# A change to a kernel

A Trainium2 kernel in raw Bass. Each change is traced through the code before it is run; then its result is given, and at the end why.

## The kernel

This version passes the check below. Parts that the changes do not touch are left out, as marked.

~~~python
from contextlib import ExitStack
import numpy as np
import concourse.bass as bass
from concourse import mybir
dt = mybir.dt
F32, F16, BF16, F8 = dt.float32, dt.float16, dt.bfloat16, dt.float8e4
I32, U16, U8 = dt.int32, dt.uint16, dt.uint8
ALU = mybir.AluOpType
ACT = mybir.ActivationFunctionType
AX = mybir.AxisListType
P = 128
BANK = 512
# ... lines 13 to 18 left out
EPS = 1e-5
FIXED = 4096.0
LT = 4
GATE_SCALE = 32.0
class Tally:
    def __init__(self, handle):
        self.handle, self.n = handle, 0
    def up(self):
        self.n += 1
        return 1
def build_program(nc, x, src, dst, et, g_w, g_ih, g_hh, g_bih, g_bhh, c_w0, c_b0, c_w1, c_b1,
                  r_w, r_self, m_win, m_bin, m_rw, m_rb, m_ww, m_wb, m_w1, m_b1, m_w2, m_b2,
                  m_cw, m_cb, m_wout, m_bout, out):
    N, D = x.shape
    E = src.shape[0]
    NT = -(-N // P)
    NP = NT * P
# ... lines 36 to 40 left out
    NC = NU * UW * WN
# ... lines 42 to 50 left out
    NCH = -(-NP // BANK)
    CUT = [P * (NT * k // NCH + (NT * k % NCH > 0)) for k in range(NCH + 1)]
    CH = [(a, min(b, N) - a) for a, b in zip(CUT, CUT[1:])]
# ... lines 54 to 62 left out
    NLAY, H = m_rw.shape[0], m_win.shape[1]
# ... lines 64 to 69 left out
    vec, act, pool, pe, sp = nc.vector, nc.scalar, nc.gpsimd, nc.tensor, nc.sync
    top = ExitStack()
    made = []
    def sem(name, ctx=top):
        return ctx.enter_context(nc.semaphore(name))
    def sbuf(ctx, name, shape, dtype):
        made.append(name)
        return ctx.enter_context(nc.sbuf_tensor(f"{name}_{len(made)}", shape, dtype))
# ... lines 78 to 81 left out
    def tiles_of(ch):
        return [(ch[0] // P + k, k) for k in range(-(-ch[1] // P))]
    def chunk_rows(ch):
        ts = tiles_of(ch)
        return P if len(ts) > 1 else rows_of(ts[0][0]), ts[0][0], len(ts)
    def chunk_of(i):
        return max(k for k in range(NCH) if CUT[k] <= i * P)
    def node_rows(ap):
        return ap[0:FULL, :].rearrange("(i p) f -> p i f", p=P), ap[FULL:N, :]
    steps = Tally(sem("dve_steps"))
    mark = {}
    def settle():
        vec.wait_ge(steps.handle, steps.n)
# ... lines 95 to 100 left out
    dinv_row = nc.dram_tensor("dinv_row", (N,), F32).ap()
# ... lines 102 to 104 left out
    bank = [psum[:, i * BANK:(i + 1) * BANK] for i in range(8)]
    A = sbuf(top, "counts", [P, NT, NC], F8)
# ... lines 107 to 110 left out
    xn = sbuf(top, "x_nodes", [P, NT, D], F32)
    ln_centered, ln_squared, ln_varied, ln_rooted = sem("ln_centered"), sem("ln_squared"), sem("ln_varied"), sem("ln_rooted")
    ln_scaled, ln_high, ln_low, rows_turned, rows_kept = sem("ln_scaled"), sem("ln_high"), sem("ln_low"), sem("rows_turned"), sem("rows_kept")
    ln_stages = {"n": 0, "split": 0, "rows": 0}
    class Norm:
        def __init__(self, ctx, hn, h16=None, residual=False, room=None):
            self.hn, self.h16, self.residual = hn, h16, residual
            if room is None:
                room = sbuf(ctx, "ln_sq", [P, 2 * LT * D], F32)[:]
            self.sq = [room[:, i * LT * D:(i + 1) * LT * D].rearrange("p (i f) -> p i f", f=D) for i in range(2)]
            self.st = sbuf(ctx, "ln_st", [P, 3, NT], F32)
            self.base, self.split = ln_stages["n"], ln_stages["split"]
            ln_stages["n"] += NGR
            ln_stages["split"] += NGR if h16 is not None else 0
# ... lines 125 to 130 left out
        def wide(self, g, k):
            s = GROUPS[g]
            return self.st[:, k, s, None].to_broadcast([P, s.stop - s.start, D])
        def dve(self, among=()):
            hn, st, h16 = self.hn, self.st, self.h16
            for x_ in range(NGR + 3):
# ... lines 137 to 151 left out
                if 0 <= x_ - 2 < NGR:
                    s = GROUPS[x_ - 2]
                    vec.wait_ge(ln_rooted, self.at(x_ - 2))
                    vec.reciprocal(st[:, 2, s], st[:, 2, s]).then_inc(steps.handle, steps.up())
                    settle()
                    vec.scalar_tensor_tensor(hn[:, s, :], hn[:, s, :], 0.0, self.wide(x_ - 2, 2), ALU.max, ALU.mult).then_inc(ln_scaled, 1)
                if 0 <= x_ - 3 < NGR:
                    g = x_ - 3
                    s = GROUPS[g]
                    if h16 is not None:
                        vec.wait_ge(ln_high, self.split_at(g))
                        vec.scalar_tensor_tensor(h16[:, 1, s, :], hn[:, s, :], FIXED, h16[:, 0, s, :], ALU.mult, ALU.subtract).then_inc(ln_low, 1)
                    if self.residual:
                        vec.wait_ge(ln_scaled, self.at(g))
                        vec.tensor_tensor(xn[:, s, :], xn[:, s, :], hn[:, s, :], ALU.add).then_inc(steps.handle, steps.up())
        def act(self, among=()):
            for x_ in range(NGR + 2):
                if x_ in among:
                    among[x_]()
                if x_ < NGR:
                    act.wait_ge(ln_centered, self.at(x_))
                    act.activation(self.square(x_), self.hn[:, GROUPS[x_], :], ACT.Square).then_inc(ln_squared, 1)
                if 0 <= x_ - 1 < NGR:
                    s = GROUPS[x_ - 1]
                    act.wait_ge(ln_varied, self.at(x_ - 1))
                    act.activation(self.st[:, 2, s], self.st[:, 1, s], ACT.Sqrt).then_inc(ln_rooted, 1)
                if 0 <= x_ - 2 < NGR and self.h16 is not None:
                    s = GROUPS[x_ - 2]
                    act.wait_ge(ln_scaled, self.at(x_ - 2))
                    act.activation(self.h16[:, 0, s, :], self.hn[:, s, :], ACT.Copy, scale=FIXED).then_inc(ln_high, 1)
        def pe_split(self, g):
            pe.wait_ge(ln_high, self.split_at(g))
            pe.wait_ge(ln_low, self.split_at(g))
    class Rows:
        def __init__(self, norm, ht):
            self.norm, self.ht, self.base = norm, ht, ln_stages["rows"]
            ln_stages["rows"] += NGR
        def last(self):
            return self.base + NGR
        def pe(self):
            for g, s in enumerate(GROUPS):
                pe.wait_ge(ln_scaled, self.norm.at(g))
                if g >= 2:
                    pe.wait_ge(rows_kept, self.base + g - 1)
                at = 0
                for i in range(s.start, s.stop):
                    r_ = rows_of(i)
                    m = pe.transpose(bank[6 + g % 2][:, at:at + r_], self.norm.hn[0:r_, i, :], ident[0:r_, 0:r_])
                    at += r_
                m.then_inc(rows_turned, 1)
        def act(self):
            for g, s in enumerate(GROUPS):
# ... lines 204 to 209 stand in the diff
        vec.tensor_scalar(work.bitcast(I32), work.bitcast(I32), 0x7F800000, None, ALU.bitwise_and).then_inc(steps.handle, steps.up())
        settle()
        vec.tensor_scalar(sc_.bitcast(I32), work.bitcast(I32), -1.0, float((127 + 14 + 127) << 23), ALU.mult, ALU.add).then_inc(steps.handle, steps.up())
        vec.tensor_scalar(inv_.bitcast(I32), work.bitcast(I32), float(14 << 23), None, ALU.subtract).then_inc(steps.handle, steps.up())
        settle()
    NL = g_w.shape[0]
    held = ExitStack()
    g_hn = sbuf(held, "g_hn", [P, NT, D], F32)
    g_h16 = sbuf(held, "g_h16", [P, 2, NT, D], F16)
    gfold = sbuf(held, "g_fold", [P, NL + 1, 3, D], F32)
# ... lines 220 to 222 left out
    early_room = xn[:].rearrange("p i f -> p (i f)").bitcast(F16)
    g_early = [early_room[:, 2 * BANK * k:2 * BANK * (k + 1)].rearrange("p (x n) -> p x n", x=2) for k in range(EARLY)]
    x_out, x_back = sem("x_out"), sem("x_back")
    AG_SCALE = GATE_SCALE / FIXED / COUNT_SCALE
    g_summed, g_summed_high, g_summed_low = (sem("g_" + n) for n in ("summed", "summed_high", "summed_low"))
# ... lines 228 to 233 left out
    with ExitStack() as c1:
# ... lines 235 to 244 left out
        with ExitStack() as c0:
# ... lines 246 to 262 left out
            norm = Norm(c0, g_hn, g_h16, residual=True)
# ... lines 264 to 521 left out
        for ci in range(EARLY):
# ... lines 523 to 534 left out
        def pe_counts():
# ... lines 536 to 554 left out
            for g in range(NG):
                q = g % 2
                ci, tiles = early_tiles(g)
# ... lines 558 to 631 left out
    deg_in, inv_out = sem("deg_in"), sem("inv_out")
    deg_rooted = sem("deg_rooted")
    class Degrees:
        def __init__(self, ctx):
            self.nd = sbuf(ctx, "nd", [EP, 3, N // EP], F32)
# ... lines 637 to 641 left out
        def act(self):
            act.wait_ge(steps.handle, mark["deg_more"])
            act.activation(self.nd[:, 1, :], self.nd[:, 1, :], ACT.Sqrt).then_inc(deg_rooted, 1)
        def dve(self):
            nd = self.nd
            vec.wait_ge(deg_in, 16)
            vec.tensor_scalar(nd[:, 1, :], nd[:, 0, :], 1.0, None, ALU.add).then_inc(steps.handle, steps.up())
            mark["deg_more"] = steps.n
            vec.tensor_scalar(nd[:, 2, :], nd[:, 0, :], 1.0, None, ALU.max).then_inc(steps.handle, steps.up())
            settle()
            vec.wait_ge(deg_rooted, 1)
            vec.reciprocal(nd[:, 1:3, :], nd[:, 1:3, :]).then_inc(steps.handle, steps.up())
            mark["inverses"] = steps.n
# ... lines 655 to 658 left out
    R = 4
# ... lines 660 to 662 left out
        j, i0, n_ = PIECES[n]
# ... lines 664 to 668 left out
    class Symmetric:
        def __init__(self, ctx):
            self.buf = [sbuf(ctx, f"sym_blocks{i}", [P, 2, SPAN * P], I32) for i in range(R)]
            self.pe_at = self.dve_at = 0
        def sp(self, among=()):
# ... lines 674 to 692 left out
        def pe_step(self, also=None):
# ... lines 694 to 696 left out
            k, bk = n % R, 6 + self.pe_at % 2
# ... lines 698 to 712 left out
        def dve_step(self):
# ... lines 714 to 716 left out
            k, bk = n % R, 6 + self.dve_at % 2
            vec.wait_ge(sym_turned, self.dve_at + 1)
            o = self.buf[k][:, :, b0 * P:(b0 + g) * P].bitcast(U16)
            t = bank[bk].rearrange("p (t x) -> p t x", t=2)[:, :, 0:g * P].bitcast(U16)
# ... lines 721 to 723 left out
        sem("g_" + n) for n in ("first_high", "first_low", "state_high", "state_low"))
    gate_max, gate_high = sem("gate_max"), sem("gate_high")
# ... lines 726 to 737 stand in the diff
            ht16 = g_hn[:].rearrange("p i f -> p (i f)").bitcast(F16)[:, 0:2 * N].rearrange("p (x n) -> p x n", x=2)
            rows = Rows(norm, ht)
            degrees = Degrees(c)
            ag16 = [sbuf(c, f"g_ag16{i}", [P, 2, BANK], F16) for i in range(2)]
# ... lines 742 to 747 stand in the diff
            def sp_gru():
                counts_out()
                degrees.sp()
                sym.sp(among={R + 2: sp_x_back})
# ... lines 752 to 757 left out
            def pe_gru():
                made = {"turned": 0}
                def other(bk):
                    if bk == BT and made["turned"]:
                        pe.wait_ge(g_low, made["turned"])
                def finish(l, ci):
                    pe.wait_ge(g_state, l * NCH + ci + 1)
                    sym.pe_bank_free(BT)
                    other(BT)
                    c_, cw = CH[ci]
                    pe_turn_to_nodes(BT, ht[:, c_:CUT[ci + 1]], CH[ci]).then_inc(g_turned, 1)
                    made["turned"] += 1
                def gate_b(l, ci):
                    n, q = l * NCH + ci, ci % 2
# ... lines 772 to 782 stand in the diff
                    m.then_inc(g_hidden, 1)
                def gate_c(l, ci):
                    n, q, cw = l * NCH + ci, ci % 2, CH[ci][1]
# ... lines 786 to 791 stand in the diff
                        m.then_inc(made_of, 1)
                def sum_tile(l, ci, i):
                    n, bk = l * NCH + ci, ci % 2
                    c_, cw = CH[ci]
                    if i == 0 and sums_before(n, ci) > 0:
                        pe.wait_ge(g_summed_low, sums_before(n, ci))
                    if l > 0 and i == tiles_of(CH[chunk_of(i)])[0][0]:
                        pe.wait_ge(g_low, (l - 1) * NCH + chunk_of(i) + 1)
                        pe.wait_ge(g_high, (l - 1) * NCH + chunk_of(i) + 1)
                    for part in range(2):
                        m = pe.matmul(bank[bk][:, 0:cw], h16[l % 2][:, part, i, :], A[:, i, c_:c_ + cw],
# ... lines 803 to 805 left out
                def sum_chunk(l, ci, gates_of=None):
                    for i in range(NT):
                        if l > 0 and ci == 0 and i == tiles_of(CH[LC - 1])[0][0]:
                            finish(l - 1, LC - 1)
                        if l > 0 and ci == 0 and i == tiles_of(CH[LC])[0][0]:
                            finish(l - 1, LC)
# ... lines 812 to 817 left out
                        for what in AMONG.get(i, ""):
                            if what == "S" and l > 0:
                                sym.pe_step(other)
                            if what == "b" and gates_of is not None:
                                gate_b(l, gates_of)
# ... lines 823 to 828 stand in the diff
                pe.wait_ge(rows_kept, rows.last())
                pe.wait_ge(gate_high, 1)
                pe.wait_ge(steps.handle, mark["gate_low"])
                sum_chunk(0, EARLY + 1, gates_of=0)
                for ci in range(1, NCH):
                    gate_b(0, ci)
                    for i, _ in tiles_of(CH[ci - 2]) if ci >= 2 else ():
                        sum_tile(1, 0, i)
                    sym.pe_step(other)
                    gate_c(0, ci)
                    finish(0, ci - 1)
                    sym.pe_step(other)
                for i, _ in tiles_of(CH[LC - 1]):
                    sum_tile(1, 0, i)
                finish(0, LC)
                for i, _ in tiles_of(CH[LC]):
                    sum_tile(1, 0, i)
                for l in range(1, NL):
# ... lines 847 to 862 stand in the diff
                    act.wait_ge(g_summed, n + 1)
                    if sums_before(n, ci) > 0:
                        act.wait_ge(g_input, sums_before(n, ci))
                    act.activation(ag16[q][:, 0, 0:cw], bank[q][:, 0:cw], ACT.Copy, scale=AG_SCALE).then_inc(g_summed_high, 1)
                def state_high(ci, made):
                    c_, cw = CH[ci]
                    act.activation(ht16[:, 0, c_:c_ + cw], ht[:, c_:c_ + cw], ACT.Copy, scale=GATE_SCALE).then_inc(made, 1)
                def gate_c(l, ci):
                    n, q, cw = l * NCH + ci, ci % 2, CH[ci][1]
                    act.wait_ge(g_reset, n + 1)
                    if before(n, ci) > 0:
                        act.wait_ge(g_state, before(n, ci))
                    act.activation(rr[q][:, 0:cw], bank[BR][:, 0:cw], ACT.Sigmoid, scale=unscale, bias=gb[:, 2, 0:1]).then_inc(g_reset_kept, 1)
                    act.wait_ge(g_update, n + 1)
                    act.activation(zz[q][:, 0:cw], bank[BZ][:, 0:cw], ACT.Sigmoid, scale=unscale, bias=gb[:, 2, 1:2]).then_inc(g_update_kept, 1)
                    act.wait_ge(g_gated_sum, n + 1)
                    act.activation(nn[q][:, 0:cw], tt[q][:, 0:cw], ACT.Tanh, scale=unscale, bias=gb[:, 0, 2:3]).then_inc(g_new, 1)
                def finish(l, ci):
                    if l == NL - 1:
                        return
                    n = l * NCH + ci
                    r_, i0, n_ = chunk_rows(CH[ci])
                    act.wait_ge(g_state, n + 1)
                    state_high(ci, g_state_high)
                    act.wait_ge(g_turned, n + 1)
                    act.activation(h16[(l + 1) % 2][0:r_, 0, i0:i0 + n_, :], bank[BT][0:r_, 0:n_ * P].rearrange("p (i f) -> p i f", f=D),
                                   ACT.Copy, scale=FIXED).then_inc(g_high, 1)
# ... lines 890 to 892 left out
                act.activation(gw16[:, 0], gfold[:], ACT.Copy, scale=gsc[:, 1:2]).then_inc(gate_high, 1)
                degrees.act()
                rows.act()
                gate_a(0, EARLY)
                act.wait_ge(rows_kept, rows.last())
                state_high(0, g_first_high)
                for ci in range(NCH):
                    if ci < LC:
                        state_high(ci + 1, g_first_high)
                    gate_c(0, ci)
                    if ci == 0:
                        gate_a(0, EARLY + 1)
                    if ci:
                        finish(0, ci - 1)
                finish(0, LC)
# ... lines 908 to 918 stand in the diff
                mark["gate_part_max"] = steps.n
                vec.wait_ge(gate_max, 1)
                vec.tensor_reduce(gsc[0:1, 0:1], bank[6][0:1, 0:P], axis=AX.X, op=ALU.max).then_inc(steps.handle, steps.up())
# ... lines 922 to 929 left out
                vec.scalar_tensor_tensor(gw16[:, 1], gfold[:], gsc[:, 1:2], gw16[:, 0], ALU.mult, ALU.subtract).then_inc(steps.handle, steps.up())
# ... lines 931 to 936 left out
                vec.memset(ht[:, N:NP], 0.0).then_inc(steps.handle, steps.up())
                vec.wait_ge(rows_kept, rows.last())
                def gate_a(l, ci):
                    n, q, cw = l * NCH + ci, ci % 2, CH[ci][1]
                    vec.wait_ge(g_summed_high, n + 1)
                    vec.scalar_tensor_tensor(ag16[q][:, 1, 0:cw], bank[q][:, 0:cw], AG_SCALE, ag16[q][:, 0, 0:cw], ALU.mult,
                                             ALU.subtract).then_inc(g_summed_low, 1)
                def first_low(ci):
                    vec.wait_ge(g_first_high, ci + 1)
                    state_low(ci, g_first_low)
                def state_low(ci, made):
# ... lines 948 to 963 stand in the diff
                    vec.wait_ge(g_update_kept, n + 1)
                    vec.tensor_tensor(t_, t_, z_, ALU.mult).then_inc(steps.handle, steps.up())
                    settle()
                    vec.tensor_tensor(h_, t_, n_, ALU.add).then_inc(g_state, 1)
                def finish(l, ci):
                    n = l * NCH + ci
                    r_, i0, n_ = chunk_rows(CH[ci])
                    s3 = bank[BT][0:r_, 0:n_ * P].rearrange("p (i f) -> p i f", f=D)
                    vec.wait_ge(g_turned, n + 1)
                    if l == NL - 1:
                        vec.wait_ge(x_back, 16)
                        o = xn[0:r_, i0:i0 + n_, :]
                        vec.tensor_tensor(o, o, s3, ALU.add).then_inc(g_low, 1)
                    else:
                        hi, lo = (h16[(l + 1) % 2][0:r_, part, i0:i0 + n_, :] for part in range(2))
                        vec.wait_ge(g_high, n + 1)
                        vec.scalar_tensor_tensor(lo, s3, FIXED, hi, ALU.mult, ALU.subtract).then_inc(g_low, 1)
                        vec.wait_ge(g_state_high, n + 1)
                        state_low(ci, g_state_low)
                def among(l, ci, gates_of=None):
                    for i in range(NT):
                        if l > 0 and ci == 0 and i == tiles_of(CH[LC - 1])[0][0]:
                            finish(l - 1, LC - 1)
                        if l > 0 and ci == 0 and i == tiles_of(CH[LC])[0][0]:
                            finish(l - 1, LC)
                        for what in AMONG.get(i, ""):
                            if what == "S":
                                sym.dve_step()
# ... lines 992 to 998 stand in the diff
                    if ci < LC:
# ... lines 1000 to 1054 stand in the diff
                    pe.wait_ge(c_again, ci + 1)
                    if ci >= 2:
                        pe.wait_ge(c_low, ci - 1)
                    pe_turn_to_nodes(6 + q, tt[q], CH[ci]).then_inc(c_turned, 1)
                def sum_chunk(second, ci):
                    bk = ci % 2
                    c_, cw = CH[ci]
                    if second and ci < 2:
                        pe.wait_ge(c_summed_kept, NCH - (NCH - 1 - ci) % 2)
                    elif ci >= 2:
                        pe.wait_ge(c_summed2_kept if second else c_summed_kept, ci - 1)
                    for i in range(NT):
                        if second:
                            if ci == 0:
                                for k in range(AHEAD, NCH):
                                    if i == tiles_of(CH[k - 1])[0][0]:
                                        again(k)
# ... lines 1072 to 1088 stand in the diff
                        pe.wait_ge(c_mixed_kept, ci - 1)
                    pe.matmul(bank[2 + q][:, 0:cw], w01[0][:], ag[q][:, 0:cw], start=True, stop=True).then_inc(c_mixed, 1)
                for ci in range(AHEAD):
                    again(ci)
                sum_chunk(True, 0)
                for ci in range(NCH):
                    if ci + 1 < NCH:
                        sum_chunk(True, ci + 1)
# ... lines 1097 to 1100 left out
                    pe.wait_ge(c_biased, ci + 1)
                    pe.wait_ge(c_added, ci - 1) if ci >= 2 else pe.wait_ge(c_low, NCH)
                    pe_turn_to_nodes(6 + q, oo[q], CH[ci]).then_inc(c_turned2, 1)
# ... lines 1104 to 1121 stand in the diff
                    act.activation(h16[0:r_, 0, i0:i0 + n_, :], bank[6 + ci % 2][0:r_, 0:n_ * P].rearrange("p (i f) -> p i f", f=D),
                                   ACT.Copy).then_inc(c_high, 1)
                for ci in range(NCH):
                    q, cw = ci % 2, CH[ci][1]
                    act.wait_ge(c_mixed2, ci + 1)
                    if ci >= 2:
# ... lines 1128 to 1135 stand in the diff
                    vec.tensor_tensor(y_, tt[ci % 2][:, 0:cw], dinv[:, c_:c_ + cw], ALU.mult).then_inc(c_scaled, 1)
                    vec.wait_ge(c_scaled, ci + 1)
                    vec.tensor_reduce(mx[:, ci:ci + 1], y_, axis=AX.X, op=ALU.max, apply_absolute_value=True).then_inc(steps.handle, steps.up())
                settle()
                vec.tensor_reduce(sc[:, 0:1], mx[:], axis=AX.X, op=ALU.max).then_inc(steps.handle, steps.up())
# ... lines 1141 to 1144 left out
                def scale_again(ci):
# ... lines 1146 to 1148 left out
                    vec.tensor_scalar(tt[ci % 2][:, 0:cw], yt[:, c_:c_ + cw], sc[:, 1:2], None, ALU.mult).then_inc(c_again, 1)
                for ci in range(AHEAD):
                    scale_again(ci)
                for ci in range(NCH):
# ... lines 1153 to 1155 left out
                    vec.tensor_tensor(lo, bank[6 + ci % 2][0:r_, 0:n_ * P].rearrange("p (i f) -> p i f", f=D), hi,
                                      ALU.subtract).then_inc(c_low, 1)
                    if ci + AHEAD < NCH:
                        scale_again(ci + AHEAD)
                for ci, (c_, cw) in enumerate(CH):
# ... lines 1161 to 1167 left out
                    vec.tensor_tensor(ag[q][:, 0:cw], ag[q][:, 0:cw], dinv[:, c_:c_ + cw], ALU.mult).then_inc(c_looped, 1)
# ... lines 1169 to 1179 left out
    r_masked, r_added, r_paired = (sem("r_" + n) for n in ("masked", "added", "paired"))
    r_summed, r_summed_kept, r_bytes, r_counted, r_counted_kept, r_inverse = (
        sem("r_" + n) for n in ("summed", "summed_kept", "bytes", "counted", "counted_kept", "inverse"))
    r_mixed, r_mixed_added, r_own, r_own_added = (sem("r_" + n) for n in ("mixed", "mixed_added", "own", "own_added"))
# ... lines 1184 to 1195 left out
    class Ready:
        def __init__(self, ctx):
            self.h2 = sbuf(ctx, "m_h", [P, NT, H], F32)
            self.hmax = sbuf(ctx, "m_hin", [P, -(-N // (BANK // 2))], F32)
            self.part = sbuf(ctx, "w_part", [P, 4, NLAY, 2], F32)
            self.wmax, self.wsc, self.winv, self.wwork = (sbuf(ctx, f"m_wmax{i}", [P, NM], F32) for i in range(4))
            self.b1 = sbuf(ctx, "m_b1", [P, NLAY, NSG * FB], F32)
            self.rw = sbuf(ctx, "m_rw", [P, NLAY, 2 * KB, NE + 1], F32)
            self.rb = sbuf(ctx, "m_rb", [P, NLAY, NE + 1], F32)
            self.wout = sbuf(ctx, "m_wo", [P, KB, D], F32)
            self.bout = sbuf(ctx, "m_bo", [P, D], F32)
            self.prio = sbuf(ctx, "m_prio", [P, NE], F32)
    def block_relations(ready):
# ... lines 1209 to 1211 left out
        UNITS = [(ch, h) for ch in CR for h in range(2)]
# ... lines 1213 to 1217 left out
        h2, part = ready.h2, ready.part
        with ExitStack() as c:
            hn = h2[:].rearrange("p i f -> p (i f)")[:, 0:NT * D].rearrange("p (i f) -> p i f", f=D)
# ... lines 1221 to 1226 left out
            h16 = sbuf(c, "r_h16", [P, 2, NT, D], F16)
            ht = sbuf(c, "r_ht", [P, N], F32)
# ... lines 1229 to 1236 left out
            norm = Norm(c, hn, h16, room=ags[:].rearrange("p k n -> p (k n)"))
# ... lines 1238 to 1273 left out
            def act_square(ci):
                n_ = input_tiles(ci)[1]
                act.wait_ge(steps.handle, mark["i_centered", ci])
                act.activation(i_sq[:, 0:n_, :], i_hn[:, 0:n_, :], ACT.Square).then_inc(i_normed, 1)
            def act_root(ci):
                n_ = input_tiles(ci)[1]
                act.wait_ge(steps.handle, mark["i_varied", ci])
                act.activation(i_st[:, 2, 0:n_], i_st[:, 1, 0:n_], ACT.Sqrt).then_inc(i_normed, 1)
# ... lines 1282 to 1285 left out
            def dve_input(ci, step):
                i0, n_ = input_tiles(ci)
                x_, hn_, st = xn[:, i0:i0 + n_, :], i_hn[:, 0:n_, :], i_st[:, :, 0:n_]
# ... lines 1289 to 1384 left out
            def pe_relations():
# ... lines 1386 to 1398 left out
                def unit_mixed(u, t):
                    ch, h = UNITS[u]
# ... lines 1401 to 1592 left out
    def block_experts(ready):
# ... lines 1594 to 1597 left out
        with ExitStack() as c:
# ... lines 1599 to 1609 left out
            with ExitStack() as c0:
                h16 = sbuf(c0, "m_h16", [P, 2, NT, H], F16)
# ... lines 1612 to 1687 left out
                def dve_layer(l):
# ... lines 1689 to 1736 left out
                    def route(ci):
# ... lines 1738 to 1748 left out
                        def wide(a):
                            return a[:, :, None].to_broadcast([R_, n_, NE])
# ... lines 1751 to 2091 left out
    def general_network():
# ... lines 2093 to 2104 left out
        def tiles(ci):
            return CG[ci][0] // P, CG[ci][1] // P
# ... lines 2107 to 2256 left out
        def normed(c, residual=False):
            hn = sbuf(c, "n_hn", [P, NT, D], F32)
            norm = Norm(c, hn, residual=residual)
# ... lines 2260 to 2264 left out
        def general_gru():
            with ExitStack() as c:
                hn = normed(c, residual=True)
                ht = sbuf(c, "n_ht", [P, NP], F32)
# ... lines 2269 to 2273 left out
                ag, mm, rr, zz, tt, nn = (sbuf(c, "n_" + n_, [P, BANK], F32) for n_ in ("ag", "mm", "rr", "zz", "tt", "nn"))
# ... lines 2275 to 2296 left out
                def pe_gates(l, c_, cw):
                    h_, m_ = ht[:, c_:c_ + cw], mm[:, 0:cw]
# ... lines 2299 to 2308 left out
                def dve_state(c_, cw):
                    h_, t_ = ht[:, c_:c_ + cw], tt[:, 0:cw]
# ... lines 2311 to 2316 left out
                NL = g_w.shape[0]
# ... lines 2318 to 2352 left out
        def general_gcn():
            with ExitStack() as c:
                hn = normed(c)
                dinv = by_node(c, "n_dinv", dinv_row)
# ... lines 2357 to 2359 left out
                ag, tt = (sbuf(c, "n_" + n_, [P, BANK], F32) for n_ in ("ag", "tt"))
# ... lines 2361 to 2397 left out
        def general_relations():
            with ExitStack() as c:
                hn = normed(c)
# ... lines 2401 to 2445 left out
        def general_experts():
            with ExitStack() as c:
# ... lines 2448 to 2464 left out
                with ExitStack() as c0:
                    hn = normed(c0)
# ... lines 2467 to 2643 left out
        def x_again():
            sp.wait_ge(x_out, 16)
            x_full, x_tail = node_rows(x)
            vec.memset(xn[:, NT - 1, :], 0.0).then_inc(steps.handle, steps.up())
            settle()
            barrier()
            fetch(xn[:, 0:NT - 1, :], x_full)
            fetch(xn[0:TAIL, NT - 1, :], x_tail)
# ... lines 2652 to 2658 left out
        general_relations()
        general_experts()
    def network():
# ... lines 2662 to 2669 stand in the diff
            block_experts(ready)
    ok = nc.values_load(flag[0:1, 0:1], min_val=0, max_val=1)
    steps_at_branch = steps.n
    ln_at_branch = dict(ln_stages)
    with nc.If(ok == 1):
        network()
    with nc.Else():
        steps.n = steps_at_branch
        ln_stages.update(ln_at_branch)
# ... lines 2679 to 2698 left out
~~~

## The check

Each version is built for the chip and then run in the instruction-level simulator with its race detector on. The run must end, and the outputs must be finite and agree with the reference within bounds. A version can fail by a data race, a semaphore race, a deadlock, NaN or inf, wrong values, a read of memory that it has not written, or a refusal by the build. The simulator fills memory that was never written with NaN and refuses most reads of bytes that still belong to an earlier tile. The race detector takes semaphore waits and drains, with what follows from them, as order. Queue order serves between TensorE's matmuls and transposes, except in the row-tile case below; on another engine it does not order a compute instruction's write after an earlier compute instruction's read, whatever the distance. It also counts as data races, when nothing orders them, two engines on one PSUM bank and 32-partition quadrant, reads included; two matmuls from different row tiles of one tiling mode into one bank and quadrant; and two Pool instructions in which different Q7 cores both read or both write the same 16 partitions, the cores being counted from each operand's start partition. A wait on an engine's compute instruction covers its earlier compute instructions. Most reads of SBUF or PSUM bytes last written under another tensor's name are refused, padding included.

## Change 1, to the kernel above

~~~diff
--- before.py
+++ after.py
@@ -204,6 +204,67 @@
                 n_ = min(s.stop * P, N) - s.start * P
                 act.wait_ge(rows_turned, self.base + g + 1)
                 act.activation(self.ht[:, s.start * P:s.start * P + n_], bank[6 + g % 2][:, 0:n_], ACT.Copy).then_inc(rows_kept, 1)
+    class ChunkNorm:
+        def __init__(self, ctx, h16):
+            self.h16 = h16
+            self.hn, self.sq = (sbuf(ctx, n_, [P, LT, D], F32) for n_ in ("ln_hn", "ln_sq"))
+            self.st = sbuf(ctx, "ln_st", [P, 3, LT], F32)
+            self.base, self.split = ln_stages["n"], ln_stages["split"]
+            ln_stages["n"] += NCH
+            ln_stages["split"] += NCH
+        def tiles(self, k):
+            i0, n_ = chunk_rows(CH[k])[1:]
+            return slice(i0, i0 + n_), n_
+        def wide(self, k, j):
+            n_ = self.tiles(k)[1]
+            return self.st[:, j, 0:n_, None].to_broadcast([P, n_, D])
+        def dve_center(self, k):
+            s, n_ = self.tiles(k)
+            m = self.st[:, 0, 0:n_]
+            vec.tensor_reduce(m, xn[:, s, :], axis=AX.X, op=ALU.add).then_inc(steps.handle, steps.up())
+            settle()
+            vec.tensor_scalar(m, m, 1.0 / D, None, ALU.mult).then_inc(steps.handle, steps.up())
+            settle()
+            vec.tensor_tensor(self.hn[:, 0:n_, :], xn[:, s, :], self.wide(k, 0), ALU.subtract).then_inc(ln_centered, 1)
+        def act_square(self, k):
+            n_ = self.tiles(k)[1]
+            act.wait_ge(ln_centered, self.base + k + 1)
+            act.activation(self.sq[:, 0:n_, :], self.hn[:, 0:n_, :], ACT.Square).then_inc(ln_squared, 1)
+        def dve_vary(self, k):
+            n_ = self.tiles(k)[1]
+            v = self.st[:, 1, 0:n_]
+            vec.wait_ge(ln_squared, self.base + k + 1)
+            vec.tensor_reduce(v, self.sq[:, 0:n_, :], axis=AX.X, op=ALU.add).then_inc(steps.handle, steps.up())
+            settle()
+            vec.tensor_scalar(v, v, 1.0 / D, EPS, ALU.mult, ALU.add).then_inc(ln_varied, 1)
+        def act_root(self, k):
+            n_ = self.tiles(k)[1]
+            act.wait_ge(ln_varied, self.base + k + 1)
+            act.activation(self.st[:, 2, 0:n_], self.st[:, 1, 0:n_], ACT.Sqrt).then_inc(ln_rooted, 1)
+        def dve_scale(self, k):
+            n_ = self.tiles(k)[1]
+            hn, r = self.hn[:, 0:n_, :], self.st[:, 2, 0:n_]
+            vec.wait_ge(ln_rooted, self.base + k + 1)
+            vec.reciprocal(r, r).then_inc(steps.handle, steps.up())
+            settle()
+            vec.scalar_tensor_tensor(hn, hn, 0.0, self.wide(k, 2), ALU.max, ALU.mult).then_inc(ln_scaled, 1)
+        def act_high(self, k):
+            s, n_ = self.tiles(k)
+            act.wait_ge(ln_scaled, self.base + k + 1)
+            act.activation(self.h16[:, 0, s, :], self.hn[:, 0:n_, :], ACT.Copy, scale=FIXED).then_inc(ln_high, 1)
+        def act_all(self, k):
+            self.act_square(k)
+            self.act_root(k)
+            self.act_high(k)
+        def dve_low(self, k):
+            s, n_ = self.tiles(k)
+            vec.wait_ge(ln_high, self.split + k + 1)
+            vec.scalar_tensor_tensor(self.h16[:, 1, s, :], self.hn[:, 0:n_, :], FIXED, self.h16[:, 0, s, :], ALU.mult,
+                                     ALU.subtract).then_inc(ln_low, 1)
+            vec.wait_ge(ln_low, self.split + k + 1)
+        def pe_split(self, k):
+            pe.wait_ge(ln_high, self.split + k + 1)
+            pe.wait_ge(ln_low, self.split + k + 1)
     def power_scale(m, sc_, inv_, work):
         vec.tensor_scalar(work, m, 1e-15, None, ALU.max).then_inc(steps.handle, steps.up())
         settle()
@@ -726,12 +787,24 @@
     g_hidden, g_reset, g_update, g_input = sem("g_hidden"), sem("g_reset"), sem("g_update"), sem("g_input")
     g_reset_kept, g_update_kept, g_new = sem("g_reset_kept"), sem("g_update_kept"), sem("g_new")
     g_gated, g_gated_sum, g_state, g_turned, g_high, g_low = (sem("g_" + n) for n in ("gated", "gated_sum", "state", "turned", "high", "low"))
+    def pe_next_sum(ci, tiles, norm_):
+        c_, cw = CH[ci]
+        for i in tiles:
+            if i == 0:
+                pe.wait_ge(g_summed_low, NL * NCH - (NCH - 1 - ci) % 2)
+            if i == tiles_of(CH[chunk_of(i)])[0][0]:
+                norm_.pe_split(chunk_of(i))
+            for part in range(2):
+                m = pe.matmul(bank[ci % 2][:, 0:cw], g_h16[:, part, i, :], A[:, i, c_:c_ + cw],
+                              start=(i == 0 and part == 0), stop=(i == NT - 1 and part == 1))
+        if tiles[-1] == NT - 1:
+            m.then_inc(c_summed, 1)
     def block_gru(sym):
         LC = NCH - 1
         BR, BZ, BI, BH, BT = 2, 3, 4, 5, 7
         PAIRS_OF = ((0, 0), (0, 1), (1, 0))
         assert NCH == EARLY + 2
-        AMONG = {1: "S", 3: "a", 4: "S", 6: "S", 7: "b", 9: "S", 11: "c", 13: "S", 16: "S", 19: "S", 22: "S"}
+        AMONG = {1: "S", 3: "a", 4: "S", 6: "S", 7: "b", 9: "S", 11: "c", 13: "Sd", 16: "S", 19: "S", 22: "S"}
         with ExitStack() as c:
             h16 = [g_h16, sbuf(c, "g_h16b", [P, 2, NT, D], F16)]
             ht = sbuf(c, "g_ht", [P, NP], F32)
@@ -742,6 +815,13 @@
             rr, zz, tt, nn = ([sbuf(c, f"g_{n_}{i}", [P, BANK], F32) for i in range(2)] for n_ in ("r", "z", "t", "n"))
             unscale, hidden_bias = gsc[:, 4:5], gsc[:, 5:6]
             gw16 = sbuf(c, "gate_w16", [P, 2, NL + 1, 3, D], F16)
+            next_norm = ChunkNorm(c, g_h16)
+            def center(k):
+                vec.wait_ge(g_low, (NL - 1) * NCH + k + 1)
+                next_norm.dve_center(k)
+            NORM_AT = {1: center, 7: next_norm.dve_vary, 16: next_norm.dve_scale, 20: next_norm.dve_low}
+            def normed_beside(l, ci):
+                return ci - 3 if l == NL - 1 and ci >= 3 else None
             def sp_x_back():
                 sp.wait_ge(g_input, EARLY)
                 sp.dma_start(xn[:].rearrange("p i f -> p (i f)"), xpark).then_inc(x_back, 16)
@@ -772,11 +852,9 @@
                     c_, cw = CH[ci]
                     pe.wait_ge(g_state_high, n - NCH + 1) if l else pe.wait_ge(g_first_high, ci + 1)
                     pe.wait_ge(g_state_low, n - NCH + 1) if l else pe.wait_ge(g_first_low, ci + 1)
-                    if n:
-                        pe.wait_ge(g_reset_kept, n)
-                        pe.wait_ge(g_update_kept, n)
-                        pe.wait_ge(g_gated_sum, n)
-                    for g, bk in enumerate((BR, BZ, BH)):
+                    for g, (bk, left) in enumerate(((BR, g_reset_kept), (BZ, g_update_kept), (BH, g_gated))):
+                        if n:
+                            pe.wait_ge(left, n)
                         for t, (wp, hp) in enumerate(PAIRS_OF):
                             m = pe.matmul(bank[bk][:, 0:cw], gw16[:, wp, NL, g, :], ht16[:, hp, c_:c_ + cw],
                                           start=(t == 0), stop=(bk == BH and t == 2))
@@ -786,6 +864,8 @@
                     pe.wait_ge(g_summed_high, n + 1)
                     pe.wait_ge(g_summed_low, n + 1)
                     for g, (bk, made_of) in enumerate(((BR, g_reset), (BZ, g_update), (BI, g_input))):
+                        if bk == BI and n:
+                            pe.wait_ge(g_gated_sum, n)
                         for t, (wp, hp) in enumerate(PAIRS_OF):
                             m = pe.matmul(bank[bk][:, 0:cw], gw16[:, wp, l, g, :], halves_of(n, ci)[:, hp, 0:cw],
                                           start=(bk == BI and t == 0), stop=(t == 2))
@@ -823,6 +903,19 @@
                             if what == "c" and gates_of is not None:
                                 gate_c(l, gates_of)
                         sum_tile(l, ci, i)
+                def last_gates():
+                    l = NL - 1
+                    t = [tiles_of(ch)[0][0] for ch in CH]
+                    gate_b(l, LC)
+                    finish(l, LC - 1)
+                    pe_next_sum(1 - LC % 2, range(0, 5), next_norm)
+                    gate_c(l, LC)
+                    pe_next_sum(1 - LC % 2, range(5, t[LC - 2]), next_norm)
+                    pe_next_sum(LC % 2, range(0, 8), next_norm)
+                    finish(l, LC)
+                    pe_next_sum(LC % 2, range(8, t[LC - 2]), next_norm)
+                    for ci in range(2):
+                        pe_next_sum(ci, range(t[LC - 2], t[LC]), next_norm)
                 sum_chunk(0, EARLY)
                 pe.wait_ge(steps.handle, mark["gate_scale"])
                 rows.pe()
@@ -847,16 +940,15 @@
                     for ci in range(NCH):
                         if ci < LC:
                             sum_chunk(l, ci + 1, gates_of=ci)
-                        else:
+                        elif l < NL - 1:
                             gate_b(l, ci)
                             gate_c(l, ci)
+                        else:
+                            last_gates()
                         if 0 < ci < LC:
                             finish(l, ci - 1)
                     if l < NL - 1:
                         sum_chunk(l + 1, 0)
-                    else:
-                        finish(l, LC - 1)
-                        finish(l, LC)
             def act_gru():
                 def gate_a(l, ci):
                     n, q, cw = l * NCH + ci, ci % 2, CH[ci][1]
@@ -908,11 +1000,21 @@
                 for l in range(1, NL):
                     for ci in range(NCH):
                         gate_a(l, ci)
+                        beside = normed_beside(l, ci + 1) if ci < LC else None
+                        if beside is not None:
+                            next_norm.act_square(beside)
+                            next_norm.act_root(beside)
+                        if (l, ci) == (NL - 1, LC):
+                            next_norm.act_all(LC - 2)
                         gate_c(l, ci)
+                        if beside is not None:
+                            next_norm.act_high(beside)
                         if 0 < ci < LC:
                             finish(l, ci - 1)
                     finish(l, LC - 1)
                     finish(l, LC)
+                for k in (LC - 1, LC):
+                    next_norm.act_all(k)
             def dve_gru():
                 vec.tensor_reduce(gsc[:, 0:1], gfold[:].rearrange("p l b o -> p (l b o)"), axis=AX.X, op=ALU.max,
                                   apply_absolute_value=True).then_inc(steps.handle, steps.up())
@@ -948,16 +1050,19 @@
                     c_, cw = CH[ci]
                     vec.scalar_tensor_tensor(ht16[:, 1, c_:c_ + cw], ht[:, c_:c_ + cw], GATE_SCALE, ht16[:, 0, c_:c_ + cw], ALU.mult,
                                              ALU.subtract).then_inc(made, 1)
-                def gate_c(l, ci):
-                    n, q = l * NCH + ci, ci % 2
-                    c_, cw = CH[ci]
-                    h_, r_, z_, t_, n_ = ht[:, c_:c_ + cw], rr[q][:, 0:cw], zz[q][:, 0:cw], tt[q][:, 0:cw], nn[q][:, 0:cw]
+                def gated(l, ci):
+                    n, q, cw = l * NCH + ci, ci % 2, CH[ci][1]
+                    r_, t_ = rr[q][:, 0:cw], tt[q][:, 0:cw]
                     vec.wait_ge(g_reset_kept, n + 1)
                     vec.wait_ge(g_hidden, n + 1)
                     vec.scalar_tensor_tensor(t_, bank[BH][:, 0:cw], hidden_bias, r_, ALU.add, ALU.mult).then_inc(g_gated, 1)
                     vec.wait_ge(g_gated, n + 1)
                     vec.wait_ge(g_input, n + 1)
                     vec.tensor_tensor(t_, t_, bank[BI][:, 0:cw], ALU.add).then_inc(g_gated_sum, 1)
+                def state(l, ci):
+                    n, q = l * NCH + ci, ci % 2
+                    c_, cw = CH[ci]
+                    h_, z_, t_, n_ = ht[:, c_:c_ + cw], zz[q][:, 0:cw], tt[q][:, 0:cw], nn[q][:, 0:cw]
                     vec.wait_ge(g_new, n + 1)
                     vec.tensor_tensor(t_, h_, n_, ALU.subtract).then_inc(steps.handle, steps.up())
                     settle()
@@ -992,7 +1097,30 @@
                             if what == "a" and gates_of is not None:
                                 gate_a(l, gates_of)
                             if what == "c" and gates_of is not None:
-                                gate_c(l, gates_of)
+                                gated(l, gates_of)
+                            if what == "d" and gates_of is not None:
+                                state(l, gates_of)
+                        if i in NORM_AT and normed_beside(l, ci) is not None:
+                            NORM_AT[i](normed_beside(l, ci))
+                def last_gates():
+                    l = NL - 1
+                    gate_a(l, LC)
+                    center(LC - 2)
+                    finish(l, LC - 1)
+                    next_norm.dve_vary(LC - 2)
+                    next_norm.dve_scale(LC - 2)
+                    gated(l, LC)
+                    next_norm.dve_low(LC - 2)
+                    center(LC - 1)
+                    state(l, LC)
+                    next_norm.dve_vary(LC - 1)
+                    next_norm.dve_scale(LC - 1)
+                    finish(l, LC)
+                    next_norm.dve_low(LC - 1)
+                    center(LC)
+                    next_norm.dve_vary(LC)
+                    next_norm.dve_scale(LC)
+                    next_norm.dve_low(LC)
                 gate_a(0, EARLY)
                 first_low(0)
                 for ci in range(NCH):
@@ -1000,55 +1128,57 @@
                         first_low(ci + 1)
                     if ci:
                         sym.dve_step()
-                    gate_c(0, ci)
+                    gated(0, ci)
                     if ci == 0:
+                        state(0, ci)
                         gate_a(0, EARLY + 1)
-                    if ci:
+                    else:
                         finish(0, ci - 1)
                         sym.dve_step()
+                        state(0, ci)
                 finish(0, LC)
                 for l in range(1, NL):
                     for ci in range(NCH):
                         if ci < LC:
                             among(l, ci + 1, gates_of=ci)
+                        elif l < NL - 1:
+                            gate_a(l, ci)
+                            gated(l, ci)
+                            state(l, ci)
                         else:
-                            gate_a(l, ci)
-                            gate_c(l, ci)
+                            last_gates()
                         if 0 < ci < LC:
                             finish(l, ci - 1)
                     if l < NL - 1:
                         among(l + 1, 0)
-                    else:
-                        finish(l, LC - 1)
-                        finish(l, LC)
             dve_gru()
             act_gru()
             pe_gru()
             sp_gru()
             assert sym.pe_at == sym.dve_at == len(STEPS)
             barrier()
+        return next_norm
     c_in, c_summed, c_summed_kept, c_mixed, c_mixed_kept = (sem("c_" + n) for n in ("in", "summed", "summed_kept", "mixed", "mixed_kept"))
     c_scaled, c_again, c_turned, c_high, c_low = (sem("c_" + n) for n in ("scaled", "again", "turned", "high", "low"))
     c_summed2, c_summed2_kept, c_looped, c_mixed2, c_biased, c_turned2, c_added = (
         sem("c_" + n) for n in ("summed2", "summed2_kept", "looped", "mixed2", "biased", "turned2", "added"))
-    def block_gcn():
+    def block_gcn(norm):
         AHEAD = 2
         with ExitStack() as c:
-            hn, h16 = g_hn, g_h16
+            h16 = g_h16
             yt = sbuf(c, "c_yt", [P, N], F32)
             dinv = sbuf(c, "c_dinv", [P, N], F32)
             w01 = [sbuf(c, f"c_w{i}", [P, D], F32) for i in range(2)]
             b01 = sbuf(c, "c_b", [P, 2], F32)
             mx = sbuf(c, "c_mx", [P, NCH], F32)
             sc = sbuf(c, "c_sc", [P, 4], F32)
-            norm = Norm(c, hn, h16)
             ag, tt, oo = ([sbuf(c, f"c_{n_}{i}", [P, BANK], F32) for i in range(2)] for n_ in ("ag", "t", "o"))
-            C_IN = 80
+            C_IN = 64
             def sp_gcn():
                 sp.dma_start(w01[0][:], c_w0).then_inc(c_in, 16)
                 sp.dma_start(w01[1][:], c_w1).then_inc(c_in, 16)
                 sp.wait_ge(inv_out, 32)
-                sp.dma_start(dinv[:], bass.AP(dinv_row.tensor, 0, [[0, P], [1, N]])).then_inc(c_in, 16)
+                sp.dma_start(dinv[:], bass.AP(dinv_row.tensor, 0, [[0, P], [1, N]])).then_inc(deg_in, 16)
             def pe_gcn():
                 def again(ci):
                     q, cw = ci % 2, CH[ci][1]
@@ -1072,17 +1202,17 @@
                             if i == tiles_of(CH[chunk_of(i)])[0][0]:
                                 pe.wait_ge(c_high, chunk_of(i) + 1)
                                 pe.wait_ge(c_low, chunk_of(i) + 1)
-                        elif i % LT == 0:
-                            norm.pe_split(i // LT)
                         for part in range(2):
                             m = pe.matmul(bank[bk][:, 0:cw], h16[:, part, i, :], A[:, i, c_:c_ + cw],
                                           start=(i == 0 and part == 0), stop=(i == NT - 1 and part == 1))
                     m.then_inc(c_summed2 if second else c_summed, 1)
-                sum_chunk(False, 0)
-                pe.wait_ge(c_in, C_IN)
+                for ci in range(2):
+                    pe_next_sum(ci, range(tiles_of(CH[NCH - 1])[0][0], NT), norm)
                 for ci in range(NCH):
-                    if ci + 1 < NCH:
-                        sum_chunk(False, ci + 1)
+                    if ci + 2 < NCH:
+                        sum_chunk(False, ci + 2)
+                    if ci == 0:
+                        pe.wait_ge(c_in, C_IN)
                     q, cw = ci % 2, CH[ci][1]
                     pe.wait_ge(c_summed_kept, ci + 1)
                     if ci >= 2:
@@ -1104,18 +1234,23 @@
             def act_gcn():
                 act.dma_start(b01[:, 0:1], c_b0.rearrange("(p a) -> p a", a=1)).then_inc(c_in, 16)
                 act.dma_start(b01[:, 1:2], c_b1.rearrange("(p a) -> p a", a=1)).then_inc(c_in, 16)
-                norm.act()
-                act.wait_ge(c_in, C_IN)
-                for ci in range(NCH):
+                def summed(ci):
                     q, cw = ci % 2, CH[ci][1]
                     act.wait_ge(c_summed, ci + 1)
                     if ci >= 2:
                         act.wait_ge(c_mixed, ci - 1)
                     act.activation(ag[q][:, 0:cw], bank[q][:, 0:cw], ACT.Copy, scale=1.0 / FIXED / COUNT_SCALE).then_inc(c_summed_kept, 1)
+                summed(0)
+                summed(1)
+                act.wait_ge(c_in, C_IN)
+                for ci in range(NCH):
+                    q, cw = ci % 2, CH[ci][1]
                     act.wait_ge(c_mixed, ci + 1)
                     if ci >= 2:
                         act.wait_ge(c_scaled, ci - 1)
                     act.activation(tt[q][:, 0:cw], bank[2 + q][:, 0:cw], ACT.Identity, bias=b01[:, 0:1]).then_inc(c_mixed_kept, 1)
+                    if ci + 2 < NCH:
+                        summed(ci + 2)
                 for ci in range(NCH):
                     r_, i0, n_ = chunk_rows(CH[ci])
                     act.wait_ge(c_turned, ci + 1)
@@ -1128,8 +1263,7 @@
                         act.wait_ge(c_turned2, ci - 1)
                     act.activation(oo[q][:, 0:cw], bank[2 + q][:, 0:cw], ACT.Identity, bias=b01[:, 1:2]).then_inc(c_biased, 1)
             def dve_gcn():
-                norm.dve()
-                vec.wait_ge(c_in, C_IN)
+                vec.wait_ge(deg_in, 32)
                 for ci, (c_, cw) in enumerate(CH):
                     y_ = yt[:, c_:c_ + cw]
                     vec.wait_ge(c_mixed_kept, ci + 1)
@@ -2662,8 +2796,7 @@
         with ExitStack() as c:
             with ExitStack() as c0:
                 sym = Symmetric(c0)
-                block_gru(sym)
-                block_gcn()
+                block_gcn(block_gru(sym))
             held.close()
             ready = Ready(c)
             block_relations(ready)
~~~

### Trace

1. Hunks in order.
 - `ChunkNorm`: single buffers `ln_hn`, `ln_sq`, `ln_st`; counts on `ln_*`.
 - `pe_next_sum`: banks 0/1, `g_h16`, `g_summed_low`, `c_summed`.
 - `AMONG` gains "d" at 13. `NORM_AT`, `center` and `normed_beside` are new.
 - PE `gate_b`/`gate_c`: one wait per bank (2, 3, 5, then 4).
 - PE, ACT and DVE `last_gates`/beside work.
 - DVE `gate_c` is split into `gated` and `state`.
 - `block_gru` returns the norm. `block_gcn` loses its Norm, `C_IN` becomes 64, and `dinv` moves to `deg_in`.
 - ACT `summed(ci)` runs two ahead.

2. Sizes. The values of N, NT and NL are left out. The keys up to 22 in `AMONG`, with `sym` asserted complete, suggest NT=24. Then NCH=6, LC=5, EARLY=4 and tile starts t=[0,4,8,12,16,20]. `NORM_AT` reaches 20 < 24. These values are used below.

3. Are all six chunks normed exactly once and in order? `normed_beside` gives 0,1,2 for ci=3,4,5 of the last layer, and `last_gates` does 3,4,5. The counts `base+k+1` therefore rise in order on every semaphore. `ln_stages` moves by NCH and each stage increments NCH times, so a later Norm's base is right even if NGR differs.

4. Does `center(k)` see its x? `vec.wait_ge(g_low, (NL - 1) * NCH + k + 1)` needs `finish(l,k)` earlier in DVE order. Trip ci=1 finishes chunk 0, and center(0) is in trip ci=2. Trip 2 finishes 1 before center(1) in trip 3. Trip 3 finishes 2 before center(2) in trip 4. Trip 4 finishes 3 before center(3) in `last_gates`. center(4) follows finish(4) and center(5) follows finish(5). That finish waits for `x_back`, so the parked x is back too.

5. Beside work, trip ci=2 (sum chunk 3, gates 2, norm 0). ACT: gate_a, square, root, gate_c, high. DVE: i=1 center, i=3 gate_a, i=7 vary, i=11 gated, i=13 sym then state, i=16 scale, i=20 low. Square needs center; gate_a on DVE needs ACT gate_a, which precedes square; vary needs square; root needs vary; gated needs ACT gate_c, after root; state needs `g_new`; high needs scale; low needs high. Every wait points to something reachable. PE's symmetric steps stand at the same i as DVE's, and PE's gate_c at 11 precedes the step at 13. No cycle arises.

6. Last gates. ACT: gate_a(5), all(3), gate_c(5), all(4), all(5). DVE: gate_a(5), center 3, finish 4, vary 3, scale 3, gated 5, low 3, center 4, state 5, vary 4, scale 4, finish 5, low 4, then chunk 5. PE: gate_b(5), finish(4), bank 0 tiles 0..4, gate_c(5), bank 0 tiles 5..11, bank 1 tiles 0..7, finish(5), bank 1 tiles 8..11, both 12..19.
 DVE finish 4 needs PE finish(4), which needs state 4 (done in trip 4). PE's splits 0 and 1 are done in trips 2 and 3, and split 2 in trip 4 at i=20. ACT all(3) needs scale 3 only, before gated 5. State 5 needs tanh. PE finish(5) needs state 5, and DVE finish 5 needs that transpose; nothing before it on PE needs low 4. Splits 3 and 4 come after. This order also resolves.

7. Races on the single buffers. `hn`: center(k+1) overwrites it after ACT high(k) and DVE low(k); `dve_low` ends with `vec.wait_ge(ln_low, self.split + k + 1)`, and before that waited `ln_high`. st0: its reader, the subtract, is covered through `ln_squared`. st1: ACT root is covered by `ln_rooted`. st2: ACT's next root follows its own `ln_scaled` wait. sq: the DVE reduce of k precedes `ln_varied`, which ACT waited on. The in-place relu reads `hn` after `ln_rooted`, whose chain includes the square. Within DVE the dependent reads are settled; by the Trainium skill's Vector page the DRAIN after every DVE op does not make them safe.

8. `g_h16` written while sums still read it? Layer l reads `h16[l % 2]`; the last layer reads `h16[(NL-1)%2]`. With NL even that is `g_h16b` and `g_h16` is free: its last readers are PE sums of layer NL-2, before the transpose behind `g_low`. With NL odd the writes would hit live data. NL is set by an input shape not printed, so this stays a risk and not a finding.

9. Banks 0/1. For ci=0 the wait is 6·NL-1, i.e. chunk 4's low done; ci=1 waits 6·NL, chunk 5's low done. `g_summed_low` is incremented after DVE waited `g_summed_high`, so ACT's read is over as well. Accumulation: only i=0, part 0 has `start`; other matmuls write other banks, and on the PSUM page a first matmul clears only its own bank's bits. The group survives the barrier; the GCN adds tiles 20..23 after `pe_split(5)`, then increments `c_summed` once per chunk. Both `c_summed` counts are correct, and the name is bound before the call.

10. Gate waits. BR waits `g_reset_kept`, BZ waits `g_update_kept`; BH is read only by the first op of `gated`, counted by `g_gated`; BI only by the second, and `if bk == BI and n` waits `g_gated_sum`. Each bank has its reader's count, n for the preceding gate.

11. Split state in layer 0. DVE: sym step, gated(ci), finish(ci-1), sym step, state(ci). ACT gate_c(ci) needs only gated; ACT finish(ci-1) needs state(ci-1), done. PE gate_b(ci+1) needs no state of ci. PE's second step on bank 7 needs `g_low` of finish(ci-1), placed before DVE's step. `tt[q]` rewrite by gated(n): `g_reset_kept` follows ACT's wait on `g_state` at `before(n, ci)`; that helper is unprinted, but state(n-2) stays earlier on DVE. `ht` rewrite: the state_low read passes through PE's `g_first_low` wait (`g_state_low` in later layers) and `g_hidden`.

12. GCN. `c_in` has four DMAs, 64. `deg_in` goes from 16 to 32 with `dinv`, and DVE waits 32 before its first `dinv` read; Degrees' single wait of 16 lies before the barrier. DVE's other inputs come after ACT's `c_in` wait through `c_mixed_kept`. PE trips: sum 2 waits kept 1, mix 0; sum 3 waits kept 2, mix 1; sum 4 waits kept 3, and ACT's summed(2) follows `c_mixed` 1. Last trips add no sum. `ag[q]` is guarded by `c_mixed` ci-1. Second pass: kept 5 and 6 cover banks 0 and 1. `c_high` writes `g_h16` after `c_turned`, later on PE than all first sums.

13. Operands: ChunkNorm uses SBUF only, with the same op forms as Norm, partitions 0..127. `ln_hn` is written by center before square reads it. Space grows by 4144 bytes per partition inside the GRU; the total cannot be formed.

14. Forecast. No printed line yields a fault. The riskiest new access is ACT's and DVE's write of `g_h16` during the last layer, closed by the `g_turned` wait in DVE's `finish(l, k)`, which stands before center(k), if NL is even. Remaining doubts are the parity of NL and space. A pass is expected.

Verdict before the run: it passes the check (chance of passing: 79 in 100).

### Result

The version passed the check. It also gave the right result on a Trainium2 chip.

## Why change 1 passed

A near version failed with a data race:

~~~text
RaceCondition: Single-core race (core 0)
READ(x_nodes_6) without proper synchronization with prior op WRITE(x_nodes_6) which is DVE instruction #663, but this READ is only synchronized with DVE instructions through #662.
Prior Instruction I-5592 : DVE TensorTensor wait:S[x_back]>=16 out=[dt.float32@x_nodes_6_set:[[3200, 128], [1, 512]]] in=[dt.float32@x_nodes_6_set:[[3200, 128], [1, 512]], dt.float32@psum_set+3584:[[4096, 128], [1, 512]]] op=AluOpType.add  update:S[g_low]++1
[cut]
~~~

From that version to this one:

~~~diff
--- before.py
+++ after.py
@@ -817,5 +817,8 @@
             gw16 = sbuf(c, "gate_w16", [P, 2, NL + 1, 3, D], F16)
             next_norm = ChunkNorm(c, g_h16)
-            NORM_AT = {1: next_norm.dve_center, 7: next_norm.dve_vary, 16: next_norm.dve_scale, 20: next_norm.dve_low}
+            def center(k):
+                vec.wait_ge(g_low, (NL - 1) * NCH + k + 1)
+                next_norm.dve_center(k)
+            NORM_AT = {1: center, 7: next_norm.dve_vary, 16: next_norm.dve_scale, 20: next_norm.dve_low}
             def normed_beside(l, ci):
                 return ci - 3 if l == NL - 1 and ci >= 3 else None
@@ -1103,5 +1106,5 @@
                     l = NL - 1
                     gate_a(l, LC)
-                    next_norm.dve_center(LC - 2)
+                    center(LC - 2)
                     finish(l, LC - 1)
                     next_norm.dve_vary(LC - 2)
@@ -1109,5 +1112,5 @@
                     gated(l, LC)
                     next_norm.dve_low(LC - 2)
-                    next_norm.dve_center(LC - 1)
+                    center(LC - 1)
                     state(l, LC)
                     next_norm.dve_vary(LC - 1)
@@ -1115,5 +1118,5 @@
                     finish(l, LC)
                     next_norm.dve_low(LC - 1)
-                    next_norm.dve_center(LC)
+                    center(LC)
                     next_norm.dve_vary(LC)
                     next_norm.dve_scale(LC)
~~~

The weakest place is `ChunkNorm.dve_center`, which reads `xn` soon after `finish` has added to it on the same Vector queue. That add increments `g_low`, not `steps`, so `settle()` does not name it. The rule is in the Vector skill page and the message: queue order and DRAIN do not make a same-engine read-after-write safe.

In trip ci=1 of the last layer `finish(l, 0)` ends the trip. Trip 2 reaches `center(0)` at i=1. The only line certain to order them is `vec.wait_ge(g_low, (NL - 1) * NCH + k + 1)`.

The near version lacked it. The message names the write, DVE #663, an add into `x_nodes_6` waiting on `x_back` and updating `g_low`, with the read covered only through #662. The reader is cut off. The write covers 512 elements, which are four tiles, and its access pattern shows no start offset, so it is the add of chunk 0. Likely the reader is the `tensor_reduce` of `dve_center` on chunk 0.

The wait matters for chunks 0 to 4. For the last two, `dve_vary(LC - 2)` settles after `finish(l, LC - 1)`, and `dve_low(LC - 1)` waits on `ln_low` after `finish(l, LC)`. These cover the earlier adds already.

The simulator run passed, and the chip run gave the right result.

The trace in hindsight. Step 4 decided it, with the right line.

Step 2 guessed "NT=24" and "NCH=6, LC=5, EARLY=4". The message's row of 3200 is 25 tiles of 128, so NT=25, NCH=7, LC=6, EARLY=5, starts 0,4,8,11,15,18,22.

- Step 3, "0,1,2 for ci=3,4,5": it is 0 to 3 for ci=3 to 6, then 4,5,6.
- Step 4, "center(3)" in `last_gates`: center(4).
- Step 6, "bank 0 tiles 0..4": bank 1, then 5..14; bank 0 takes tiles 0..7, then 8..14, and both take 15..21. Its chunk numbers 3, 4 and 5 in the last gates are 4, 5 and 6, the splits done before them are 0 to 3 (split 3 in trip 5), and "Splits 3 and 4" are 4 and 5.
- Step 9, "6·NL-1" for ci=0: 7·NL, and 7·NL-1 for ci=1. "Tiles 20..23": 22..24, after `pe_split(6)` and not "`pe_split(5)`".
- Step 12, "kept 5 and 6": 7 for bank 0 and 6 for bank 1.

The orderings survive. Step 8's parity rested on an unprinted NL; the pass points to an even NL and settles space. Step 11 leaned on the unprinted `before`.

To carry over. When a stage is moved to read a buffer soon after another Vector instruction writes it, check which semaphore that write increments and that a wait on it, on a later Vector instruction or on another engine's instruction that follows such a wait, or an explicit drain, stands before the read.
